# A change to a kernel

A Trainium2 kernel in raw Bass. Each change is traced through the code before it is run; then its result is given, and at the end why.

## The inputs

From the reference program:

~~~python
kernel_name = 'mk_perceiver_d1_seqx_r8_d3f6a2'
~~~

The reference program's inputs, by name, type and shape:

~~~text
x: float32 [1, 128, 512]
ctx_4096: float32 [1, 2048, 512]
mask_BxSxS2_ff0: float32 [1, 128, 2048]
L0_xattn_wq: float32 [512, 4096]
L0_xattn_wk: float32 [512, 1024]
L0_xattn_wv: float32 [512, 1024]
L0_xattn_wo: float32 [4096, 512]
L0_attn_in_proj_w: float32 [18560, 512]
L0_attn_conv_w: float32 [10240, 1, 4]
L0_attn_conv_b: float32 [10240]
L0_attn_dt_bias: float32 [128]
L0_attn_A_log: float32 [128]
L0_attn_D: float32 [128]
L0_attn_norm_weight: float32 [8192]
L0_attn_out_proj_w: float32 [512, 8192]
L0_ffn_weight_quantized: int32 [131072]
L0_ffn_weight_scales: float32 [512, 32]
L0_ffn_weight_zero_points: int32 [512, 32]
L0_ffn_bias: float32 [512]
~~~

## The kernel

This version passes the check below. Parts that the changes do not touch are left out, as marked.

~~~python
from contextlib import ExitStack
import numpy as np
import concourse.bass as bass
# ... lines 4 to 9 stand in the diff
X_AXIS = mybir.AxisListType.X
P = 128
DM = 512
KC = DM // P
SK = 2048
KB = SK // 512
KT = SK // P
G = 8
HG = 4
DH = 128
INTER = 8192
# ... lines 21 to 24 left out
MH = 128
# ... lines 26 to 29 left out
QG = 32
PAIRS = (slice(0, KC // 2), slice(KC // 2, KC))
# ... lines 32 to 37 stand in the diff
def at_least(eng, sem, count):
    if not isinstance(count, int) or count > 0:
        eng.wait_ge(sem, count)
def keep_wait_apart(eng):
    eng.nop(nofuse=True)
def build(nc, x, mask, ctx_t, rope_k_cos, rope_k_sin, rope_q_cos, rope_q_sin, wk, wv, wq, wo, w_dt, w_bc,
          w_hs, w_gate, w_out, conv_w, conv_b, dt_bias, a_log, d_skip, norm_w, q_packed, q_scale, q_zero,
          q_bias, out):
    with ExitStack() as whole:
        def sb(name, shape, dt=F32, scope=whole):
            return scope.enter_context(nc.sbuf_tensor(name, shape, dt))
# ... lines 49 to 56 left out
        ident = sb("ident", [P, P])
        ones = sb("ones", [P, P])
        ones_r = sb("ones_r", [P, P], F32R)
        ident_r = sb("ident_r", [P, P], F32R)
# ... lines 61 to 68 left out
        k_hi = sb("k_hi", [P, SK], F32R, attn)
        k_lo = sb("k_lo", [P, SK], F32R, attn)
        v_hi = sb("v_hi", [P, KT, DH], F32R, attn)
# ... lines 72 to 78 stand in the diff
        sb("rope_a_first", [P, 512], F32, third)
# ... lines 80 to 89 left out
        pt_hi = [pt_hi_01[:, 0, :], pt_hi_01[:, 1, :], pt_hi_2[:, :]]
        pt_lo = [pt_lo_01[:, 0, :], pt_lo_01[:, 1, :], pt_lo_2[:, :]]
# ... lines 92 to 97 left out
        wqo_raw = sb("wqo_raw", [P, KC, 512], F32, arriving)
# ... lines 99 to 104 left out
        cos_q = sb("cos_q", [P, DH // 2], F32, attn)
        sin_q = sb("sin_q", [P, DH // 2], F32, attn)
        block_max = sb("block_max", [P, HG, KB], F32, attn)
        neg_max = sb("neg_max", [P, HG], F32, attn)
        row_sum = sb("row_sum", [P, HG], F32, attn)
        inv_hi = sb("inv_hi", [P, HG], F32R, attn)
        inverse = sb("inverse", [P, HG], F32, attn)
# ... lines 112 to 118 left out
        output.close()
# ... lines 120 to 125 stand in the diff
        arriving = ExitStack()
        w_gate_sb = sb("w_gate_sb", [P, 2, KC, 512], F32, arriving)
        arriving.close()
# ... lines 129 to 131 left out
        w_dt_sb = sb("w_dt_sb", [P, KC, MH], F32, mam)
# ... lines 133 to 191 left out
        bank = [whole.enter_context(nc.psum_tensor(f"bank{i}", [P, 512], F32)) for i in range(8)]
        ring_a = bank[0:4]
        ring_b = bank[4:6]
        pv_bank, oq_bank = bank[6], bank[7]
        last_pv_bank = [pv_bank, ring_a[1]]
# ... lines 197 to 202 stand in the diff
        bc_bank = [bank[0], bank[2], bank[3], bank[4]]
# ... lines 204 to 207 left out
        def ygT_bank(t, c):
# ... lines 209 to 211 left out
                return bank[0]
# ... lines 213 to 236 stand in the diff
        block = whole.enter_context(nc.Block())
        @block.sync
        def _(sp):
            sp.dma_start(xres[:, :], x).then_inc(s["xres_ready"], 16)
            sp.dma_start(wk_raw[:, :, :], wk[0]).then_inc(s["wk_in"], 16)
            def load_context(b):
                sp.dma_start(ctx_raw[:, b, :, :], ctx_t[:, :, b * 512:(b + 1) * 512]).then_inc(ctx_in[b], 16)
            def load_rope_k(b):
                blk = slice(b * 512, (b + 1) * 512)
                sp.dma_start(cos_k[:, blk], rope_k_cos[:, blk]).then_inc(rope_k_in[b], 16)
                sp.dma_start(sin_k[:, blk], rope_k_sin[:, blk]).then_inc(rope_k_in[b], 16)
            for i, two in enumerate(PAIRS):
# ... lines 249 to 256 stand in the diff
            load_rope_k(1)
# ... lines 258 to 260 left out
            sp.dma_start(mask_sb[:, :], mask).then_inc(s["mask_in"], 16)
            sp.wait_ge(s["qproj_ready"], 1)
            sp.dma_start(wqo_raw[:, :, :], wq[1]).then_inc(s["wq_in"], 16)
            sp.wait_ge(s["kproj_ready"], KB)
# ... lines 265 to 281 stand in the diff
                sp.dma_start(decay[:, slot, :, :].rearrange("p h l -> p (h l)"),
                             decay_rows[c, :].partition_broadcast(P)).then_inc(decay_in[slot], 16)
            sp.wait_ge(s["vproj_ready"], KB * G)
            sp.dma_start(packed[:, :, :], q_packed).then_inc(s["dequant_in"], 16)
            sp.dma_start(scale_sb[:, :, :], q_scale).then_inc(s["dequant_in"], 16)
# ... lines 287 to 293 stand in the diff
            sp.dma_start(cb[:, :], conv_b).then_inc(s["small_in"], 16)
            sp.dma_start(nw[:, :], norm_w).then_inc(s["small_in"], 16)
# ... lines 296 to 299 left out
            sp.dma_start(bias_bc[:, :], q_bias.partition_broadcast(P)).then_inc(s["bias_in"], 16)
# ... lines 301 to 307 stand in the diff
                sp.dma_start(w_gate_sb[:, i, :, :], w_gate[i]).then_inc(gate_in[i], 16)
# ... lines 309 to 344 left out
        def _(pe):
            def pairs(dst, left_hi, left_lo, right_hi, right_lo, first, last):
                pe.matmul(dst, left_hi, right_hi, start=first, stop=False)
                pe.matmul(dst, left_hi, right_lo, start=False, stop=False)
                return pe.matmul(dst, left_lo, right_hi, start=False, stop=last)
# ... lines 350 to 361 left out
            def first_head(g):
                return isinstance(g, int) and g == 0
            def project_k_block(g, b):
                if b == 0:
                    pe.wait_ge(s["wk_lo_ready"], g + 1)
                if not first_head(g):
                    pe.wait_ge(s["scores_masked"], HG * KB * g - KB + b + 1)
                for c in range(KC):
                    if first_head(g):
                        pe.wait_ge(s["ctx_lo_ready"], 2 * b + c // 2 + 1 if b < 3 else 7)
                    last = pairs(ring_a[b][:, :], wk_hi[:, c, :], wk_lo[:, c, :],
                                 ctx_hi[:, c, b * 512:(b + 1) * 512], ctx_lo[:, c, b * 512:(b + 1) * 512],
                                 c == 0, c == KC - 1)
                last.then_inc(s["kproj_ready"], 1)
# ... lines 376 to 386 left out
            def transpose_q(g):
                pe.wait_ge(s["qrope_add"], g + 1)
                if not first_head(g):
                    pe.wait_ge(s["v_lo_ready"], KB * g - 1)
                for h in range(HG):
                    last = pe.transpose(ring_b[0][:, h * P:(h + 1) * P].bitcast(F32R),
                                        rope_a_r[:, 0, h * P:(h + 1) * P], ident_r[:, :])
                last.then_inc(s["qT_mm"], 1)
            def project_qk_and_first_v(g):
# ... lines 396 to 403 stand in the diff
                if b == 0:
                    pe.wait_ge(s["wv_lo_ready"], g + 1)
                if not first_head(g):
                    pe.wait_ge(s["krope_mul"], KB * g + b + 1)
                elif b == 2:
                    pe.wait_ge(s["krope_mul"], 1)
                elif b == 3:
                    pe.wait_ge(s["v_copied"], 1)
                dst = first_v_bank[b] if first_head(g) else ring_a[b]
                for c in range(KC):
                    last = pairs(dst[:, :], wv_hi[:, c, :], wv_lo[:, c, :],
                                 ctx_hi[:, c, b * 512:(b + 1) * 512], ctx_lo[:, c, b * 512:(b + 1) * 512],
                                 c == 0, c == KC - 1)
                last.then_inc(s["vproj_ready"], 1)
# ... lines 418 to 427 stand in the diff
                    dst = ring_b[b % 2][:, t * P:(t + 1) * P]
                    if first_head(g):
                        last = pe.transpose(dst, first_v[b][:, t * P:(t + 1) * P], ident[:, :])
# ... lines 431 to 433 left out
            def scores(g):
                pe.wait_ge(s["qT_lo_ready"], g + 1)
                for h in range(HG):
                    for b in range(KB):
                        j = KB * h + b
                        if h == 0:
                            if b < 2:
                                pe.wait_ge(s["xres_ready"], HG * g + 16 - HG + b + 1)
                            pe.wait_ge(s["k_lo_ready"], KB * g + b + 1)
                            pe.wait_ge(s["v_copied"], KB * g + b + 1)
                        else:
                            pe.wait_ge(s["scores_masked"], HG * KB * g + j - KB + 1)
                        pairs(ring_a[b][:, :], qT_hi[:, h, :], qT_lo[:, h, :], k_hi[:, b * 512:(b + 1) * 512],
# ... lines 447 to 483 stand in the diff
                    pe.wait_ge(s["probs_ready"], HG * (G - 1) + 2)
                    pe.wait_ge(s["v_lo_ready"], KB * G)
                elif u == HALF_STEPS:
                    pe.wait_ge(s["probs_ready"], HG * G - 1)
                    pe.wait_ge(s["last_exp"], KB)
                if u >= 2:
                    pe.wait_ge(s["pt_lo_ready"], KT * (G - 1) + u - 1)
# ... lines 491 to 495 left out
            def last_values(u):
                pair, step = u // HALF_STEPS, u % HALF_STEPS
# ... lines 498 to 502 left out
                if step == HALF_STEPS - 1:
                    last.then_inc(s["pv_ready"], 1)
            def last_project_out(pair, half):
                dst, cols = (oq_bank, bank[0])[half], HALVES[half]
                pe.wait_ge(s["attn_lo_ready"], G + pair)
                for h in (2 * pair, 2 * pair + 1):
# ... lines 509 to 515 stand in the diff
                        pe.wait_ge(s["scores_masked"], HG * KB * G - KB + 1)
# ... lines 517 to 523 stand in the diff
                        last_values(u - 2)
                last_values(KT - 2)
                pe.wait_ge(s["wo_lo_ready"], G)
# ... lines 527 to 532 left out
            def project_out(g):
                pe.wait_ge(s["wo_lo_ready"], g + 1)
                pe.wait_ge(s["attn_lo_ready"], g + 1)
                pe.wait_ge(s["inverse_ready"], g + 1)
                for h in range(HG):
# ... lines 538 to 544 stand in the diff
            project_q(0)
            project_k_block(0, 1)
            project_v_block(0, 0)
# ... lines 548 to 565 left out
            scores(G - 1)
            attend_last()
# ... lines 568 to 574 stand in the diff
            def project_transposed(dst, w, done):
# ... lines 576 to 603 left out
            def last_out(i, half):
# ... lines 605 to 608 left out
                if i == 0 and half == 0:
                    pe.wait_ge(s["out_added"], n)
                for t in range(4):
                    pe.wait_ge(s["ygT_lo_ready"], 4 * (2 * n + i) + t + 1)
# ... lines 613 to 619 stand in the diff
                at_least(pe, s["x_ready"], c)
                for t in range(4):
                    last = pe.transpose(bank[3][:, t * P:(t + 1) * P].bitcast(F32R), hsT_r[:, i, t, :], ident_r[:, :])
# ... lines 623 to 717 left out
            for dst, cols in zip((bank[5], bank[0]), HALVES):
# ... lines 719 to 722 left out
                last.then_inc(s["ffn_mm"], 1)
        @block.scalar
        def _(act):
            def wq_high(g):
                act.wait_ge(s["wq_in"], 16 * (g + 1))
                act.activation(wqo_hi[:, :, :], wqo_raw[:, :, :], ACT.Copy).then_inc(s["wq_hi_ready"], 1)
            def wo_high(g):
# ... lines 730 to 736 stand in the diff
                act.wait_ge(s["qT_mm"], g + 1)
                act.activation(qT_hi[:, :, :].rearrange("p h t -> p (h t)"), ring_b[0][:, :], ACT.Copy)\
# ... lines 739 to 743 left out
            def q_and_k_high(g):
                k_high(g, 0)
                q_high(g)
                k_high(g, 1)
# ... lines 748 to 756 stand in the diff
            def v_high(g, b):
                act.wait_ge(s["vT_mm"], KB * g + b + 1)
                act.activation(v_hi[:, 4 * b:4 * b + 4, :].rearrange("p t d -> p (t d)"), ring_b[b % 2][:, :],
                               ACT.Copy).then_inc(s["v_hi_ready"], 1)
            def v_rest(g):
                for b in range(KB - 1):
# ... lines 763 to 765 left out
                    if b + 2 < KB:
                        v_copy(g, b + 2)
            def last_exp_block(b):
# ... lines 769 to 803 stand in the diff
            act.wait_ge(first_ctx_in[0], 16)
# ... lines 805 to 837 left out
            act.activation(rope_b[:, 1, :], first_v_bank[KB - 1][:, :], ACT.Copy).then_inc(s["v_copied"], 1)
            v_high(0, 2)
# ... lines 840 to 860 stand in the diff
            act.wait_ge(s["dt_step"], 2)
            act.activation(dt_t[:, 1, :], dt_t[:, 0, :], ACT.Exp).then_inc(s["dt_act"], 1)
            act.wait_ge(s["dt_act"], 1)
            act.activation(dt_t[:, 2, :], dt_t[:, 1, :], ACT.Ln, bias=1.0).then_inc(s["dt_act"], 1)
            for i in range(BCC):
                act.wait_ge(s["bc_mm"], i + 1)
                for t in range(4):
                    tile = 4 * i + t
                    act.activation(bc_acc[:, tile, :], bc_bank[i][:, t * P:(t + 1) * P], ACT.Identity,
                                   bias=cb[:, INTER // P + tile:INTER // P + tile + 1],
                                   scale=cw[:, INTER // P + tile, 3:4]).then_inc(s["bc_tap"], 1)
# ... lines 872 to 893 left out
            def tap_step(n, i):
# ... lines 895 to 898 left out
                for t in range(4):
                    act.activation(conv[:, i, t, :], hs_bank(n, i)[:, t * P:(t + 1) * P], ACT.Identity,
                                   bias=cb[:, bass.ds(4 * c + t, 1)],
                                   scale=cw[:, bass.ds(4 * c + t, 1), 3:4].rearrange("p a b -> p (a b)"))\
# ... lines 903 to 910 left out
            def chunk_act(n, i, last_chunk):
# ... lines 912 to 941 left out
                for t in range(4):
                    act.activation((y_last_hi if last_chunk else y_gT_hi)[:, t, :], ygT_bank(t, c)[:, t * P:(t + 1) * P], ACT.Identity,
                                   scale=nw[:, bass.ds(4 * c + t, 1)]).then_inc(s["ygT_hi_ready"], 1)
# ... lines 945 to 971 left out
        def _(dve):
# ... lines 973 to 984 left out
            def k_rotate(g, b):
                blk, slot = slice(b * 512, (b + 1) * 512), (b + 1) % 2
                dve.wait_ge(s["kproj_ready"], KB * g + b + 1)
                if b == 0 and not (isinstance(g, int) and g == 0):
                    dve.wait_ge(s["k_lo_ready"], KB * g)
                    dve.wait_ge(s["vT_mm"], KB * g)
                if b == 1:
                    dve.wait_ge(s["qT_mm"], g + 1)
                if b >= 2:
                    dve.wait_ge(s["k_lo_ready"], KB * g + b - 1)
                dve.tensor_tensor(rope_a[:, slot, :], ring_a[b][:, :], cos_k[:, blk], ALU.mult)
                dve.tensor_tensor(rope_b[0:64, slot, :], ring_a[b][64:128, :], sin_k[64:128, blk], ALU.mult)
                dve.tensor_tensor(rope_b[64:128, slot, :], ring_a[b][0:64, :], sin_k[0:64, blk], ALU.mult)\
                    .then_inc(s["krope_mul"], 1)
                dve.wait_ge(s["krope_mul"], KB * g + b + 1)
                dve.tensor_tensor(rope_a[:, slot, :], rope_a[:, slot, :], rope_b[:, slot, :], ALU.add)\
                    .then_inc(s["krope_add"], 1)
            def q_rotate(g):
# ... lines 1003 to 1010 left out
                dve.tensor_tensor(qb[:, :, 1, :], q[:, :, 0, :], sin, ALU.mult).then_inc(s["qrope_mul"], 1)
# ... lines 1012 to 1014 left out
            def q_low(g):
                dve.wait_ge(s["qT_hi_ready"], g + 1)
# ... lines 1017 to 1028 stand in the diff
                dve.tensor_tensor(v_lo[:, 4 * b:4 * b + 4, :].rearrange("p t d -> p (t d)"), ring_b[b % 2][:, :],
                                  v_hi[:, 4 * b:4 * b + 4, :].rearrange("p t d -> p (t d)").bitcast(F32),
                                  ALU.subtract).then_inc(s["v_lo_ready"], 1)
            def row_max(g, h):
                dve.wait_ge(s["scores_masked"], HG * KB * g + KB * (h + 1))
                dve.tensor_reduce(neg_max[:, h:h + 1], block_max[:, h, :], X_AXIS, ALU.max, negate=True)\
                    .then_inc(s["neg_max_ready"], 1)
# ... lines 1036 to 1042 stand in the diff
                            out=probs[:, h, b * 512:(b + 1) * 512], in0=ring_a[b][:, :],
                            in1=mask_sb[:, b * 512:(b + 1) * 512], scale=1.0, scalar=LOWEST, op0=ALU.add, op1=ALU.max,
                            accum_out=block_max[:, h, b:b + 1]).then_inc(s["scores_masked"], 1)
# ... lines 1046 to 1064 left out
            def last_sums_step(t):
                if t == 2:
                    dve.wait_ge(s["probs_ready"], HG * G - 1)
                    last_invert(first_three, G)
                if t == 3:
                    last_split_inverse(first_three, 1)
                if t == 5:
                    last_diagonal(last_diag_hi, first_three, inv_sum)
                if t == 6:
                    dve.wait_ge(s["inv_lo_ready"], 1)
                    last_diagonal(last_diag_lo, first_three, inv_lo)
                if t == 8:
                    dve.wait_ge(s["last_exp"], KB)
                    dve.tensor_reduce(row_sum[:, fourth], block_max[:, HG - 1, :], X_AXIS, ALU.add)\
                        .then_inc(s["last_sum_ready"], 1)
                    dve.wait_ge(s["last_sum_ready"], 1)
                    last_invert(fourth, G + 1)
                if t == 9:
                    last_split_inverse(fourth, 2)
                if t == 10:
                    last_diagonal(last_diag_hi, fourth, inv_sum)
                    dve.wait_ge(s["inv_lo_ready"], 2)
                    last_diagonal(last_diag_lo, fourth, inv_lo).then_inc(s["diag_ready"], 1)
# ... lines 1088 to 1094 stand in the diff
                two = slice(2 * pair, 2 * pair + 2)
                dve.wait_ge(s["attn_hi_ready"], G + pair)
                dve.tensor_tensor(attn_lo[:, two, :].rearrange("p h t -> p (h t)"),
                                  probs[:, 1, 256 * pair:256 * (pair + 1)],
                                  attn_hi[:, two, :].rearrange("p h t -> p (h t)").bitcast(F32), ALU.subtract)\
                    .then_inc(s["attn_lo_ready"], 1)
            def inverse_sums(g):
                dve.wait_ge(s["probs_ready"], HG * (g + 1))
# ... lines 1103 to 1122 stand in the diff
                dve.scalar_tensor_tensor(xres[:, :], head_out_bank[h][:, :], inverse[:, h:h + 1], xres[:, :], ALU.mult,
                                         ALU.add).then_inc(s["xres_ready"], 1)
# ... lines 1125 to 1129 left out
            dve.wait_ge(s["xres_ready"], 16)
# ... lines 1131 to 1133 left out
            def ctx_low(b, i, pieces=slice(0, KC)):
                dve.wait_ge(s["ctx_hi_ready"], i)
                dve.tensor_tensor(ctx_lo[:, pieces, b * 512:(b + 1) * 512], ctx_raw[:, b, pieces, :],
# ... lines 1137 to 1143 stand in the diff
            dve.tensor_tensor(qx_lo[:, :, :].rearrange("p c t -> p (c t)"), oq_bank[:, :],
                              qx_hi[:, :, :].rearrange("p c t -> p (c t)").bitcast(F32), ALU.subtract)\
                .then_inc(s["qx_lo_ready"], 1)
            ctx_low(0, 2, PAIRS[1])
            for two, high, low in zip(PAIRS, ("first_wq_hi", "wq_hi_ready"), ("first_wq_lo", "wq_lo_ready")):
                dve.wait_ge(s[high], 1)
                dve.tensor_tensor(wqo_lo[:, two, :], wqo_raw[:, two, :], wqo_hi[:, two, :].bitcast(F32), ALU.subtract)\
# ... lines 1151 to 1157 stand in the diff
            first_k_rotate(0)
# ... lines 1159 to 1165 left out
            v_low(0, 2)
# ... lines 1167 to 1173 stand in the diff
                v_low(g + 1, 1)
# ... lines 1175 to 1178 left out
            def low_digits():
                dve.wait_ge(s["dequant_in"], 48)
# ... lines 1181 to 1185 left out
            def subtract_zeros(rows):
                dve.wait_ge(s["digits_ready"], 2)
                for o in rows:
                    dve.tensor_tensor(levels[:, o, :].rearrange("p (g k) -> p g k", g=QG),
                                      digits[:, o, :, :].rearrange("p (g k) two -> p g (k two)", g=QG),
# ... lines 1191 to 1209 stand in the diff
            dve.scalar_tensor_tensor(dt_t[:, 0, :], dt_x[:, :], -1.0, dt_x[:, :], ALU.mult, ALU.min)\
# ... lines 1211 to 1260 left out
            def scale_weights(rows):
                dve.wait_ge(s["digits_off"], KC)
                for o in rows:
                    last = dve.tensor_tensor(weights[:, o, :].rearrange("p (g k) -> p g k", g=QG),
# ... lines 1265 to 1356 left out
            scale_weights(range(KC // 2, KC))
# ... lines 1358 to 1364 stand in the diff
            dve.wait_ge(s["norm_stats"], 6)
            dve.bn_aggr(mean_var[:, :], stats[:, :, :].rearrange("p a b -> p (a b)")).then_inc(s["norm_agg"], 1)
            dve.wait_ge(s["norm_agg"], 3)
            dve.tensor_scalar(xn[:, :], xres[:, :], mean_var[:, 0:1], None, ALU.subtract).then_inc(s["xn_ready"], 1)
            dve.wait_ge(s["xn_ready"], 3)
            dve.wait_ge(s["bias_in"], 16)
            dve.tensor_tensor(xres[:, :], xres[:, :], bias_bc[:, :], ALU.add).then_inc(s["ffn_bias"], 1)
# ... lines 1372 to 1379 left out
        def _(pool):
# ... lines 1381 to 1403 left out
            def wqo_low(hi_ready, done, g):
                pool.wait_ge(hi_ready, g + 1)
                pool.tensor_tensor(wqo_lo[:, :, :], wqo_raw[:, :, :], wqo_hi[:, :, :].bitcast(F32), ALU.subtract)\
                    .then_inc(done, 1)
# ... lines 1408 to 1418 stand in the diff
            k_low(0)
            with pool.Fori(1, G) as g:
# ... lines 1421 to 1541 left out
~~~

## The check

Each version is built for the chip and then run in the instruction-level simulator with its race detector on. The run must end, and the outputs must be finite and agree with the reference within bounds. A version can fail by a data race, a semaphore race, a deadlock, NaN or inf, wrong values, a read of memory that it has not written, or a refusal by the build. The simulator fills memory that was never written with NaN and refuses most reads of bytes that still belong to an earlier tile. The race detector takes semaphore waits and drains, with what follows from them, as order. Queue order serves between TensorE's matmuls and transposes, except in the row-tile case below; on another engine it does not order a compute instruction's write after an earlier compute instruction's read, whatever the distance. It also counts as data races, when nothing orders them, two engines on one PSUM bank and 32-partition quadrant, reads included; two matmuls from different row tiles of one tiling mode into one bank and quadrant; and two Pool instructions in which different Q7 cores both read or both write the same 16 partitions, the cores being counted from each operand's start partition. A wait on an engine's compute instruction covers its earlier compute instructions. Most reads of SBUF or PSUM bytes last written under another tensor's name are refused, padding included.

## Change 1, to the kernel above

~~~diff
--- before.py
+++ after.py
@@ -4,6 +4,7 @@
 from concourse import mybir
 F32 = mybir.dt.float32
 F32R = mybir.dt.float32r
+F16 = mybir.dt.float16
 I32 = mybir.dt.int32
 ALU = mybir.AluOpType
 ACT = mybir.ActivationFunctionType
@@ -32,6 +33,7 @@
 HALF_STEPS = KT // 2
 HALVES = (slice(0, DM // 2), slice(DM // 2, DM))
 EPS = 1e-5
+HALF_SCALE = 2.0 ** 15
 LOWEST = -3.4028234663852886e38
 SUM_STEPS = (1, 3)
 LAST_SPREAD = 12
@@ -72,7 +74,13 @@
         v_lo = sb("v_lo", [P, KT, DH], F32R, attn)
         cos_k = sb("cos_k", [P, SK], F32, attn)
         sin_k = sb("sin_k", [P, SK], F32, attn)
+        under_mask = ExitStack()
+        high_23 = sb("high_23", [P, 2, SK], F16, under_mask)
+        under_mask.close()
         mask_sb = sb("mask_sb", [P, SK], F32, attn)
+        under_parts = ExitStack()
+        high_01 = sb("high_01", [P, 2, SK], F16, under_parts)
+        under_parts.close()
         pt_hi_01 = sb("pt_hi_01", [P, 2, 512], F32R, attn)
         pt_lo_01 = sb("pt_lo_01", [P, 2, 512], F32R, attn)
         third = ExitStack()
@@ -120,6 +128,9 @@
         turned = ExitStack()
         probs_r = sb("probs_r", [P, HG, SK], F32R, turned)
         turned.close()
+        in_halves = ExitStack()
+        halves = sb("halves", [P, HG, 2, SK], F16, in_halves)
+        in_halves.close()
         probs = sb("probs", [P, HG, SK], F32, attn)
         attn.close()
         mam = ExitStack()
@@ -197,6 +208,7 @@
         last_diag_hi, last_diag_lo = wk_hi[:, :, :], wk_lo[:, :, :]
         first_v_bank = [bank[6], oq_bank, ring_a[0], bank[6]]
         first_v = [ctx_raw[:, b, 0, :] for b in range(KB - 1)]
+        high_half = [high_01[:, 0, :], high_01[:, 1, :], high_23[:, 0, :], high_23[:, 1, :]]
         head_out_bank = [ring_a[0], ring_a[1], pv_bank, oq_bank]
         inv_sum, inv_lo = oq_bank[:, 0:HG], oq_bank[:, HG:2 * HG]
         dt_bank = bank[1]
@@ -213,24 +225,25 @@
             return bank[3] if isinstance(c, int) and c == CH - 1 and t >= 2 else bank[4]
         def hs_bank(n, i):
             return bank[6] if isinstance(n, int) and n == 0 and i == 1 else bank[0]
-        names = """consts_ready ones_r_ready ident_r_ready mask_in tables_in bias_in wk_in wv_in
+        names = """consts_ready rounded_ready mask_in bias_in wk_in wv_in
             wq_in wo_in out_stored xres_half_added norm_stats norm_agg norm_eps norm_rstd xn_ready xnT_mm xnT_ready
             qx_hi_ready qx_lo_ready first_wq_hi first_wq_lo wq_hi_ready wq_lo_ready wo_hi_ready wo_lo_ready
             attn_hi_ready attn_lo_ready ctx_hi_ready ctx_lo_ready wk_hi_ready wk_lo_ready wv_hi_ready wv_lo_ready
             kproj_ready krope_mul krope_add k_hi_ready k_lo_ready qproj_ready qrope_mul qrope_add qT_mm qT_hi_ready
             qT_lo_ready vproj_ready v_copied vT_mm v_hi_ready v_lo_ready scores_ready scores_masked neg_max_ready
-            probs_ready pT_mm pt_hi_ready pt_lo_ready pv_ready inv_sum_ready inv_hi_ready inv_lo_ready diag_ready
-            bcast_mm bcast_ready attn_out_ready oproj_ready xres_ready small_in dequant_in dt_in gate_in0 gate_in1
+            probs_ready high_half_ready low_half_ready turned_high pv_step pT_mm pt_hi_ready pt_lo_ready pv_ready inv_sum_ready inv_hi_ready inv_lo_ready diag_ready
+            bcast_mm bcast_ready attn_out_ready oproj_ready xres_ready small_in dequant_in gate_in0 gate_in1
             hs_in0 hs_in1 bc_in0 bc_in1 wout_in0 wout_in1 dt_mm dt_step dt_act neg_a first_step_zero second_hs_copied tap_product a_dt_ready bc_mm bc_tap bc_tap_added bc_conv
             bc_act_ready aT_mm step_decay_ready decay_rows_stored decay_in0 decay_in1 same_step_ready scan_ready g_mm
             digits_ready digits_off weights_ready wT_mm wT_ready hs_mm hs_tap hs_conv hs_act hsT_mm x_ready m_ready
             gate_mm gate_act y_mm y_sum y_gated square_ready xnT_hi_ready xnT_lo_ready gate_hi_ready gate_lo_ready
             first_gate_lo wout_hi_ready wout_lo_ready ygT_mm ygT_hi_ready ygT_lo_ready out_mm ms_sum
-            ms_eps_ready scale_ready out_added ffn_mm ffn_bias ffn_added o_half_mm out_half_mm last_exp last_gate_lo
+            ms_eps_ready scale_ready out_added ffn_mm ffn_bias ffn_added half_mm last_exp last_gate_lo
             last_sum_ready inverse_ready""".split()
         s = {n: whole.enter_context(nc.semaphore(n)) for n in names}
         first_ctx_in = [whole.enter_context(nc.semaphore(f"first_ctx_in{i}")) for i in range(2)]
-        ctx_in = [whole.enter_context(nc.semaphore(f"ctx_in{b}")) for b in range(KB)]
+        ctx_in = [None] + [whole.enter_context(nc.semaphore(f"ctx_in{b}")) for b in range(1, KB)]
+        turned_low = [whole.enter_context(nc.semaphore(f"turned_low{i}")) for i in range(2)]
         rope_k_in = [whole.enter_context(nc.semaphore(f"rope_k_in{b}")) for b in range(KB)]
         gate_in, hs_in, bc_in, wout_in, decay_in = ([s[f"{n}{i}"] for i in range(2)]
                                                     for n in ("gate_in", "hs_in", "bc_in", "wout_in", "decay_in"))
@@ -249,8 +262,8 @@
                 sp.dma_start(ctx_raw[:, 0, two, :], ctx_t[:, two, 0:512]).then_inc(first_ctx_in[i], 16)
             sp.dma_start(wqo_raw[:, :, :], wq[0]).then_inc(s["wq_in"], 16)
             load_context(1)
-            sp.dma_start(cos_q[:, :], rope_q_cos).then_inc(s["tables_in"], 16)
-            sp.dma_start(sin_q[:, :], rope_q_sin).then_inc(s["tables_in"], 16)
+            sp.dma_start(cos_q[:, :], rope_q_cos).then_inc(rope_k_in[0], 16)
+            sp.dma_start(sin_q[:, :], rope_q_sin).then_inc(rope_k_in[0], 16)
             load_rope_k(0)
             sp.dma_start(wv_raw[:, :, :], wv[0]).then_inc(s["wv_in"], 16)
             load_context(2)
@@ -265,17 +278,43 @@
             sp.dma_start(wk_raw[:, :, :], wk[1]).then_inc(s["wk_in"], 16)
             sp.wait_ge(s["vproj_ready"], KB)
             sp.dma_start(wv_raw[:, :, :], wv[1]).then_inc(s["wv_in"], 16)
+            def turn_low(g, h):
+                sp.wait_ge(s["low_half_ready"], HG * g + h + 1)
+                keep_wait_apart(sp)
+                sp.dma_start_transpose(halves[:, h, 1, :].rearrange("p (t q) -> p t q", q=P), halves[:, h, 0, :])\
+                    .then_inc(turned_low[h % 2], 16)
+            def turn_high(g, h):
+                sp.wait_ge(turned_low[h % 2], 32 * g + 16 * (h // 2 + 1))
+                keep_wait_apart(sp)
+                sp.dma_start_transpose(halves[:, h, 0, :].rearrange("p (t q) -> p t q", q=P), high_half[h])\
+                    .then_inc(s["turned_high"], 16)
+            def reload_mask(g):
+                sp.wait_ge(s["turned_high"], 16 * HG * (g + 1))
+                sp.dma_start(mask_sb[:, :], mask).then_inc(s["mask_in"], 16)
+            def turn_first_heads(g):
+                turn_low(g, 0)
+                turn_low(g, 1)
+                sp.wait_ge(s["qproj_ready"], g + 2)
+                sp.dma_start(wqo_raw[:, :, :], wo[g]).then_inc(s["wo_in"], 16)
+                turn_high(g, 0)
+                turn_high(g, 1)
+                turn_low(g, 2)
+                turn_high(g, 2)
+            def turn_last_head(g):
+                turn_low(g, 3)
+                turn_high(g, 3)
+                reload_mask(g)
             with sp.Fori(2, G) as g:
-                sp.wait_ge(s["qproj_ready"], g)
-                sp.dma_start(wqo_raw[:, :, :], wo[g - 2]).then_inc(s["wo_in"], 16)
+                turn_first_heads(g - 2)
                 sp.wait_ge(s["kproj_ready"], KB * g)
                 sp.dma_start(wk_raw[:, :, :], wk[g]).then_inc(s["wk_in"], 16)
+                turn_last_head(g - 2)
                 sp.wait_ge(s["vproj_ready"], KB * g)
                 sp.dma_start(wv_raw[:, :, :], wv[g]).then_inc(s["wv_in"], 16)
                 sp.wait_ge(s["oproj_ready"], HG * (g - 1))
                 sp.dma_start(wqo_raw[:, :, :], wq[g]).then_inc(s["wq_in"], 16)
-            sp.wait_ge(s["qproj_ready"], G)
-            sp.dma_start(wqo_raw[:, :, :], wo[G - 2]).then_inc(s["wo_in"], 16)
+            turn_first_heads(G - 2)
+            turn_last_head(G - 2)
             sp.wait_ge(s["oproj_ready"], HG * (G - 1))
             sp.dma_start(wqo_raw[:, :, :], wo[G - 1]).then_inc(s["wo_in"], 16)
             def load_decay(c, slot):
@@ -287,7 +326,7 @@
             sp.dma_start(zero_sb[:, :, :], q_zero).then_inc(s["dequant_in"], 16)
             for i in range(2):
                 sp.dma_start(w_gate_sb[:, i, :, :], w_bc[i]).then_inc(gate_in[i], 16)
-            sp.dma_start(w_dt_sb[:, :, :], w_dt).then_inc(s["dt_in"], 16)
+            sp.dma_start(w_dt_sb[:, :, :], w_dt).then_inc(s["small_in"], 16)
             for dst, src in ((dtb_bc, dt_bias), (alog_bc, a_log), (d_bc, d_skip)):
                 sp.dma_start(dst[:, :], src.partition_broadcast(P)).then_inc(s["small_in"], 16)
             sp.dma_start(cw[:, :, :], conv_w).then_inc(s["small_in"], 16)
@@ -301,7 +340,7 @@
             sp.wait_ge(s["scores_ready"], HG * KB * G)
             for i in range(2):
                 if i == 1:
-                    sp.wait_ge(s["pv_ready"], G + 1)
+                    sp.wait_ge(s["pv_ready"], 2)
                 sp.dma_start(w_bc_sb[:, i, :, :], w_bc[2 + i]).then_inc(bc_in[i], 16)
             for i in range(2):
                 sp.wait_ge(s["bc_mm"], i + 1)
@@ -396,8 +435,8 @@
                 project_k_block(g, 0)
                 project_q(g)
                 project_k_block(g, 1)
+                project_k_block(g, 2)
                 transpose_q(g)
-                project_k_block(g, 2)
                 project_k_block(g, 3)
                 project_v_block(g, 0)
             def project_v_block(g, b):
@@ -418,10 +457,7 @@
             def transpose_v_block(g, b):
                 pe.wait_ge(s["v_copied"], KB * g + b + 1)
                 if b == 0:
-                    if first_head(g):
-                        pe.wait_ge(s["qT_lo_ready"], 1)
-                    else:
-                        pe.wait_ge(s["pt_lo_ready"], KT * g)
+                    pe.wait_ge(s["qT_lo_ready"], g + 1)
                 if b >= 2:
                     pe.wait_ge(s["v_lo_ready"], KB * g + b - 1)
                 for t in range(4):
@@ -447,37 +483,19 @@
                               k_lo[:, b * 512:(b + 1) * 512], True, True).then_inc(s["scores_ready"], 1)
                     if h == 0:
                         transpose_v_block(g, KB - 1)
-            def transpose_probs(g, t):
-                if t == 0:
-                    pe.wait_ge(s["probs_ready"], HG * (g + 1))
-                    pe.wait_ge(s["v_lo_ready"], KB * (g + 1))
-                else:
-                    if t >= 2:
-                        pe.wait_ge(s["pt_lo_ready"], KT * g + t - 1)
-                for h in range(HG):
-                    last = pe.transpose(ring_b[(t + 1) % 2][:, h * P:(h + 1) * P].bitcast(F32R),
-                                        probs_r[:, h, t * P:(t + 1) * P], ident_r[:, :])
-                last.then_inc(s["pT_mm"], 1)
             def spread_inverse_sums(hi, lo):
                 pe.matmul(oq_bank[:, :].rearrange("p (h t) -> p h t", h=HG), ones_r[:, :], hi, start=True, stop=False)
                 pe.matmul(oq_bank[:, :].rearrange("p (h t) -> p h t", h=HG), ones_r[:, :], lo, start=False, stop=True)\
                     .then_inc(s["bcast_mm"], 1)
             def attend(g):
-                for t in range(KT + 2):
-                    if t == 1:
-                        pe.wait_ge(s["qT_lo_ready"], g + 2)
-                    if t == 2:
-                        project_v_block(g + 1, 1)
-                    if t < KT:
-                        transpose_probs(g, t)
-                    if t == KT + 1:
-                        project_v_block(g + 1, 2)
-                    if t >= 2:
-                        j = t - 2
-                        pe.wait_ge(s["pt_lo_ready"], KT * g + j + 1)
-                        last = pairs(pv_bank[:, :], v_hi[:, j, :], v_lo[:, j, :], pt_hi[j % 3], pt_lo[j % 3],
-                                     j == 0, j == KT - 1)
-                last.then_inc(s["pv_ready"], 1)
+                project_v_block(g + 1, 1)
+                project_v_block(g + 1, 2)
+                pe.wait_ge(s["v_lo_ready"], KB * (g + 1))
+                for t in range(KT):
+                    pe.wait_ge(s["pt_hi_ready"], KT * g + t + 1)
+                    pe.wait_ge(s["pt_lo_ready"], KT * g + t + 1)
+                    pairs(pv_bank[:, :], v_hi[:, t, :], v_lo[:, t, :], pt_hi[t % 3], pt_lo[t % 3], t == 0, t == KT - 1)\
+                        .then_inc(s["pv_step"], 1)
             def last_transpose(u):
                 pair, tile = u // HALF_STEPS, 2 * (u % HALF_STEPS)
                 if u == 0:
@@ -509,7 +527,7 @@
                     last = pairs(dst[:, 0:DM // 2], attn_hi[:, h, :], attn_lo[:, h, :], wqo_hi[:, h, cols],
                                  wqo_lo[:, h, cols], h == 0, h == HG - 1)
                 if pair == 1:
-                    last.then_inc(s["o_half_mm"], 1)
+                    last.then_inc(s["half_mm"], 1)
             def attend_last():
                 for u in range(KT):
                     if u == 2:
@@ -517,7 +535,7 @@
                         turn_identity(16, ring_a[0])
                     last_transpose(u)
                     if u == LAST_SPREAD:
-                        pe.wait_ge(s["ones_r_ready"], 1)
+                        pe.wait_ge(s["rounded_ready"], 1)
                         pe.wait_ge(s["diag_ready"], 1)
                         spread_inverse_sums(last_diag_hi, last_diag_lo)
                     if u >= 2:
@@ -538,7 +556,7 @@
                     pairs(head_out_bank[h][:, :], attn_hi[:, h, :], attn_lo[:, h, :], wqo_hi[:, h, :],
                           wqo_lo[:, h, :], True, True).then_inc(s["oproj_ready"], 1)
             pe.wait_ge(s["consts_ready"], 3)
-            pe.wait_ge(s["ident_r_ready"], 1)
+            pe.wait_ge(s["rounded_ready"], 2)
             transpose_norm(1)
             turn_identity(14, bank[4])
             project_k_block(0, 0)
@@ -568,7 +586,7 @@
             transpose_norm(2)
             turn_identity(6, bank[4])
             pe.wait_ge(s["xnT_ready"], 1)
-            pe.wait_ge(s["dt_in"], 16)
+            pe.wait_ge(s["small_in"], 112)
             for c in range(KC):
                 last = pe.matmul(dt_bank[:, 0:MH], xnT[:, c, :], w_dt_sb[:, c, :], start=c == 0, stop=c == KC - 1)
             last.then_inc(s["dt_mm"], 1)
@@ -613,7 +631,7 @@
                     last = pairs(dst[:, 0:DM // 2], hi[:, t, :], lo[:, t, :], w_out_hi[:, i, t, cols],
                                  w_out_lo[:, i, t, cols], i == 0 and t == 0, i == 1 and t == 3)
                 if i == 1:
-                    last.then_inc(s["out_half_mm"], 1)
+                    last.then_inc(s["half_mm"], 1)
             def transpose_hs(n, i):
                 c = 2 * n + i
                 pe.wait_ge(s["hs_act"], c + 1)
@@ -730,7 +748,7 @@
                 act.wait_ge(s["wo_in"], 16 * (g + 1))
                 act.activation(wqo_hi[:, :, :], wqo_raw[:, :, :], ACT.Copy).then_inc(s["wo_hi_ready"], 1)
             def attn_high(g):
-                act.wait_ge(s["pv_ready"], g + 1)
+                act.wait_ge(s["pv_step"], KT * (g + 1))
                 act.activation(attn_hi[:, :, :].rearrange("p h t -> p (h t)"), pv_bank[:, :], ACT.Copy)\
                     .then_inc(s["attn_hi_ready"], 1)
             def q_high(g):
@@ -748,9 +766,36 @@
                 wo_high(g - 1)
                 k_high(g, 2)
                 k_high(g, 3)
+            def exps_and_halves(g):
+                for h in range(HG):
+                    act.wait_ge(s["neg_max_ready"], HG * g + h + 1)
+                    act.activation(probs[:, h, :], probs[:, h, :], ACT.Exp, bias=neg_max[:, h:h + 1],
+                                   accum_out=row_sum[:, h:h + 1]).then_inc(s["probs_ready"], 1)
+                    act.wait_ge(s["probs_ready"], HG * g + h + 1)
+                    if h == 2:
+                        act.wait_ge(s["scores_masked"], HG * KB * (g + 1))
+                    act.activation(high_half[h], probs[:, h, :], ACT.Copy, scale=HALF_SCALE)\
+                        .then_inc(s["high_half_ready"], 1)
+            def turned_high_parts(g):
+                for t in range(KT):
+                    if t == 0:
+                        act.wait_ge(s["turned_high"], 16 * HG * (g + 1))
+                    if t == 2:
+                        act.wait_ge(s["k_lo_ready"], KB * (g + 2))
+                    if t >= 3:
+                        act.wait_ge(s["pv_step"], KT * g + t - 2)
+                    act.activation(pt_hi[t % 3].rearrange("p (h q) -> p h q", h=HG), halves[:, :, 0, t * P:(t + 1) * P],
+                                   ACT.Copy).then_inc(s["pt_hi_ready"], 1)
+                    if t == SUM_STEPS[1]:
+                        act.wait_ge(s["inv_sum_ready"], g + 1)
+                        act.activation(inverse[:, :], inv_sum, ACT.Copy, scale=1.0 / HALF_SCALE)\
+                            .then_inc(s["inverse_ready"], 1)
+                v_copy(g + 1, 1)
             def v_copy(g, b):
                 act.wait_ge(s["vproj_ready"], KB * g + max(b, 2 * (b % 2)) + 1)
                 act.wait_ge(s["krope_add"], KB * g + KB)
+                if b == 1:
+                    act.wait_ge(s["pv_step"], KT * g - 1)
                 if b >= 2:
                     act.wait_ge(s["vT_mm"], KB * g + b - 1)
                 act.activation(rope_b[:, b % 2, :], ring_a[b][:, :], ACT.Copy).then_inc(s["v_copied"], 1)
@@ -769,35 +814,30 @@
                 h, blk = HG - 1, slice(b * 512, (b + 1) * 512)
                 act.activation(probs[:, h, blk], probs[:, h, blk], ACT.Exp, bias=neg_max[:, h:h + 1],
                                accum_out=block_max[:, h, b:b + 1]).then_inc(s["last_exp"], 1)
-            def exps(g, last_head):
-                for h in range(HG - last_head):
-                    act.wait_ge(s["neg_max_ready"], HG * g + h + 1)
+            def last_exps():
+                for h in range(HG - 1):
+                    act.wait_ge(s["neg_max_ready"], HG * (G - 1) + h + 1)
                     act.activation(probs[:, h, :], probs[:, h, :], ACT.Exp, bias=neg_max[:, h:h + 1],
                                    accum_out=row_sum[:, h:h + 1]).then_inc(s["probs_ready"], 1)
             def last_attn_high(pair):
                 act.wait_ge(s["attn_out_ready"], pair + 1)
                 act.activation(attn_hi[:, 2 * pair:2 * pair + 2, :].rearrange("p h t -> p (h t)"),
                                probs[:, 1, 256 * pair:256 * (pair + 1)], ACT.Copy).then_inc(s["attn_hi_ready"], 1)
-            def pt_high(g, last_head):
-                for t in range(KT):
-                    if t == 2:
-                        act.wait_ge(s["k_lo_ready"], KB * (g + (1 if last_head else 2)))
-                    if last_head and t % 2 == 1 and t // 2 < KB:
-                        if t == 1:
+            def last_pt_high():
+                for u in range(KT):
+                    if u == 2:
+                        act.wait_ge(s["k_lo_ready"], KB * G)
+                    if u % 2 == 1 and u // 2 < KB:
+                        if u == 1:
                             act.wait_ge(s["neg_max_ready"], HG * G)
-                        last_exp_block(t // 2)
-                    act.wait_ge(s["pT_mm"], KT * g + t + 1)
-                    act.activation(pt_hi[t % 3], ring_b[(t + 1) % 2][:, :], ACT.Copy).then_inc(s["pt_hi_ready"], 1)
-                    if not last_head and t == SUM_STEPS[1]:
-                        act.wait_ge(s["inv_sum_ready"], g + 1)
-                        act.activation(inverse[:, :], inv_sum, ACT.Copy).then_inc(s["inverse_ready"], 1)
-                    if last_head and t == LAST_SPREAD:
+                        last_exp_block(u // 2)
+                    act.wait_ge(s["pT_mm"], u + 1)
+                    act.activation(pt_hi[u % 3], ring_b[(u + 1) % 2][:, :], ACT.Copy).then_inc(s["pt_hi_ready"], 1)
+                    if u == LAST_SPREAD:
                         act.wait_ge(s["bcast_mm"], 1)
                         act.activation(probs[:, 2, 0:512], oq_bank[:, :], ACT.Copy).then_inc(s["bcast_ready"], 1)
-                    if last_head and t == KT - 2:
+                    if u == KT - 2:
                         last_attn_high(0)
-                if not last_head:
-                    v_copy(g + 1, 1)
             def ctx_high(b, pieces=slice(0, KC)):
                 act.activation(ctx_hi[:, pieces, b * 512:(b + 1) * 512], ctx_raw[:, b, pieces, :], ACT.Copy)\
                     .then_inc(s["ctx_hi_ready"], 1)
@@ -840,21 +880,21 @@
             with act.Fori(0, G - 1) as g:
                 v_high(g, KB - 1)
                 wq_high(g + 1)
-                exps(g, False)
+                exps_and_halves(g)
                 q_and_k_high(g + 1)
                 v_copy(g + 1, 0)
-                pt_high(g, False)
+                turned_high_parts(g)
                 v_rest(g + 1)
             v_high(G - 1, KB - 1)
-            exps(G - 1, True)
-            pt_high(G - 1, True)
+            last_exps()
+            last_pt_high()
             last_attn_high(1)
             act.wait_ge(s["xnT_mm"], 2)
             act.activation(xnT[:, :, :].rearrange("p c t -> p (c t)"), oq_bank[:, :], ACT.Copy)\
                 .then_inc(s["xnT_ready"], 1)
             act.wait_ge(s["xnT_ready"], 1)
             act.activation(xnT_hi[:, :, :], xnT[:, :, :], ACT.Copy).then_inc(s["xnT_hi_ready"], 1)
-            act.wait_ge(s["small_in"], 96)
+            act.wait_ge(s["small_in"], 112)
             act.activation(alog_bc[:, :], alog_bc[:, :], ACT.Exp).then_inc(s["neg_a"], 1)
             act.activation(same_step_bank[:, :].rearrange("p (h l) -> p h l", h=4),
                            ident[:, :].unsqueeze(1).broadcast_to([P, 4, P]), ACT.Copy).then_inc(s["same_step_ready"], 1)
@@ -1017,12 +1057,20 @@
                 dve.tensor_tensor(qT_lo[:, :, :].rearrange("p h t -> p (h t)"), ring_b[0][:, :],
                                   qT_hi[:, :, :].rearrange("p h t -> p (h t)").bitcast(F32), ALU.subtract)\
                     .then_inc(s["qT_lo_ready"], 1)
+            def low_half(g, h):
+                dve.wait_ge(s["high_half_ready"], HG * g + h + 1)
+                dve.scalar_tensor_tensor(halves[:, h, 0, :], probs[:, h, :], HALF_SCALE, high_half[h], ALU.mult,
+                                         ALU.subtract).then_inc(s["low_half_ready"], 1)
             def q_and_k(g):
+                low_half(g - 1, 0)
+                low_half(g - 1, 1)
                 k_rotate(g, 0)
                 q_rotate(g)
+                low_half(g - 1, 2)
                 k_rotate(g, 1)
+                low_half(g - 1, 3)
+                k_rotate(g, 2)
                 q_low(g)
-                k_rotate(g, 2)
                 k_rotate(g, 3)
             def v_low(g, b):
                 dve.wait_ge(s["v_hi_ready"], KB * g + b + 1)
@@ -1036,7 +1084,7 @@
             def mask_scores(g):
                 for h in range(HG):
                     for b in range(KB):
-                        dve.wait_ge(s["mask_in"], 16)
+                        dve.wait_ge(s["mask_in"], 16 * (g + 1))
                         dve.wait_ge(s["scores_ready"], HG * KB * g + KB * h + b + 1)
                         keep_wait_apart(dve)
                         dve.tensor_tensor_reduce(
@@ -1088,7 +1136,7 @@
             def last_scale_out(pair):
                 two = slice(256 * pair, 256 * (pair + 1))
                 dve.wait_ge(s["bcast_ready"], 1)
-                dve.wait_ge(s["pv_ready"], G + pair)
+                dve.wait_ge(s["pv_ready"], 1 + pair)
                 dve.tensor_tensor(probs[:, 1, two], last_pv_bank[pair][:, 0:DM // 2], probs[:, 2, two], ALU.mult)\
                     .then_inc(s["attn_out_ready"], 1)
             def last_attn_low(pair):
@@ -1103,20 +1151,28 @@
                 if not (isinstance(g, int) and g == 0):
                     dve.wait_ge(s["qT_mm"], g + 2)
                 dve.reciprocal(inv_sum, row_sum[:, :]).then_inc(s["inv_sum_ready"], 1)
-            def pt_low(g, last_head):
+            def turned_low_parts(g):
                 for t in range(KT):
-                    dve.wait_ge(s["pt_hi_ready"], KT * g + t + 1)
+                    if t == 0:
+                        for low in turned_low:
+                            dve.wait_ge(low, 32 * (g + 1))
+                        dve.wait_ge(s["turned_high"], 16 * HG * (g + 1))
+                    if t >= 3:
+                        dve.wait_ge(s["pv_step"], KT * g + t - 2)
+                    dve.tensor_copy(pt_lo[t % 3].rearrange("p (h q) -> p h q", h=HG), halves[:, :, 1, t * P:(t + 1) * P])\
+                        .then_inc(s["pt_lo_ready"], 1)
+                    if t == SUM_STEPS[0]:
+                        inverse_sums(g)
+            def last_pt_low():
+                for t in range(KT):
+                    dve.wait_ge(s["pt_hi_ready"], KT * (G - 1) + t + 1)
                     dve.tensor_tensor(pt_lo[t % 3], ring_b[(t + 1) % 2][:, :], pt_hi[t % 3].bitcast(F32), ALU.subtract)\
                         .then_inc(s["pt_lo_ready"], 1)
-                    if last_head:
-                        last_sums_step(t)
-                        if t == KT - 3:
-                            last_scale_out(0)
-                        if t == KT - 2:
-                            last_attn_low(0)
-                        continue
-                    if t == SUM_STEPS[0]:
-                        inverse_sums(g)
+                    last_sums_step(t)
+                    if t == KT - 3:
+                        last_scale_out(0)
+                    if t == KT - 2:
+                        last_attn_low(0)
             def add_head(g, h):
                 dve.wait_ge(s["oproj_ready"], HG * g + h + 1)
                 dve.wait_ge(s["xres_ready"], 16 + HG * g + h)
@@ -1137,7 +1193,7 @@
                                   ctx_hi[:, pieces, b * 512:(b + 1) * 512].bitcast(F32), ALU.subtract)\
                     .then_inc(s["ctx_lo_ready"], 1)
             def first_k_rotate(b):
-                dve.wait_ge(rope_k_in[b], 32)
+                dve.wait_ge(rope_k_in[b], 64 if b == 0 else 32)
                 k_rotate(0, b)
             ctx_low(0, 1, PAIRS[0])
             dve.wait_ge(s["qx_hi_ready"], 1)
@@ -1151,7 +1207,7 @@
                     .then_inc(s[low], 1)
             ctx_low(1, 3, PAIRS[0])
             ctx_low(1, 4, PAIRS[1])
-            dve.wait_ge(s["tables_in"], 32)
+            dve.wait_ge(rope_k_in[0], 64)
             q_rotate(0)
             ctx_low(2, 5, PAIRS[0])
             ctx_low(2, 6, PAIRS[1])
@@ -1167,7 +1223,7 @@
             with dve.Fori(0, G - 1) as g:
                 mask_scores(g)
                 q_and_k(g + 1)
-                pt_low(g, False)
+                turned_low_parts(g)
                 attn_low(g)
                 v_low(g + 1, 0)
                 add_head(g, 0)
@@ -1191,19 +1247,19 @@
                                       zero_sb[:, o, :].unsqueeze(2).broadcast_to([P, QG, DM // QG]), ALU.subtract)\
                         .then_inc(s["digits_off"], 1)
             mask_scores(G - 1)
-            pt_low(G - 1, True)
+            last_pt_low()
             last_scale_out(1)
             last_attn_low(1)
             for half, src in enumerate((oq_bank, bank[0])):
                 cols = HALVES[half]
-                dve.wait_ge(s["o_half_mm"], half + 1)
+                dve.wait_ge(s["half_mm"], half + 1)
                 dve.tensor_tensor(xres[:, cols], xres[:, cols], src[:, 0:DM // 2], ALU.add)\
                     .then_inc(s["xres_half_added"], 1)
                 half_stats(2, half)
             layer_norm(2, low_digits)
             high_digits()
             subtract_zeros(range(KC))
-            dve.wait_ge(s["small_in"], 96)
+            dve.wait_ge(s["small_in"], 112)
             dve.wait_ge(s["dt_mm"], 1)
             dve.tensor_tensor(dt_x[:, :], dt_bank[:, 0:MH], dtb_bc[:, :], ALU.add).then_inc(s["dt_step"], 1)
             dve.wait_ge(s["dt_step"], 1)
@@ -1358,7 +1414,7 @@
             dve.wait_ge(s["scale_ready"], CH // 2)
             for half, src in enumerate((bank[6], bank[0])):
                 cols = HALVES[half]
-                dve.wait_ge(s["out_half_mm"], half + 1)
+                dve.wait_ge(s["half_mm"], half + 3)
                 dve.scalar_tensor_tensor(xres[:, cols], src[:, 0:DM // 2], group_scale[:, 0:1], xres[:, cols],
                                          ALU.mult, ALU.add).then_inc(s["xres_half_added"], 1)
                 half_stats(3, half)
@@ -1408,11 +1464,11 @@
             pool.memset(half_neg[:, :], -0.5).then_inc(s["consts_ready"], 1)
             pool.memset(ones[:, :], 1.0).then_inc(s["consts_ready"], 1)
             pool.wait_ge(s["consts_ready"], 2)
-            pool.tensor_copy(ones_r[:, :], ones[:, :]).then_inc(s["ones_r_ready"], 1)
+            pool.tensor_copy(ones_r[:, :], ones[:, :]).then_inc(s["rounded_ready"], 1)
             pool.affine_select(out=ident[:, :], in_=ones[:, :], compare_op=ALU.is_equal, fill=0.0, base=0,
                                pattern=[[-1, P]], channel_multiplier=1).then_inc(s["consts_ready"], 1)
             pool.wait_ge(s["consts_ready"], 3)
-            pool.tensor_copy(ident_r[:, :], ident[:, :]).then_inc(s["ident_r_ready"], 1)
+            pool.tensor_copy(ident_r[:, :], ident[:, :]).then_inc(s["rounded_ready"], 1)
             norm_scale(1)
             split_wk(0)
             split_wv(0)
~~~

### Trace

1. Hunks in order.
- F16 and HALF_SCALE constants are added.
- high_23 is placed under mask_sb, high_01 under pt_hi_01/pt_lo_01, and halves under probs.
- Semaphores: ones_r/ident_r become rounded_ready; tables_in folds into rope_k_in[0]; dt_in folds into small_in; the two half sems become half_mm; turned_low, turned_high, pv_step, high_half_ready and low_half_ready are new.
- SP gets transposing DMAs, a mask reload and a new loop order.
- PE: transpose_q moves after k block 2; transpose_probs goes; attend is rewritten; pv_ready becomes last-head only.
- ACT: exps_and_halves, turned_high_parts, a v_copy wait, last_* forms.
- DVE: low_half, a new q_and_k order, turned_low_parts, mask and count changes.

2. Sizes. high_23 is 2·2048·2 = 8192 bytes, and so is mask_sb. high_01 is 8192 bytes; pt_hi_01 plus pt_lo_01 are 4096+4096. halves holds 2·2048·2 = 8192 bytes per head, as probs does. All three overlays fit, with no growth.

3. Merged counts. small_in now has w_dt, three broadcasts, cw, cb, nw: 7·16 = 112, matching every wait shown. rope_k_in[0] gets four DMAs, and both waits ask 64, the full sum. half_mm reaches 2 after attention, so "half + 3" asks 3 and 4. rounded_ready: ones_r is first, and ident_r follows `pool.wait_ge(s["consts_ready"], 3)`, whose affine_select covers ones_r; PE waits 2 early. ctx_in[0] is None, and block 0 uses first_ctx_in. These close by count.

4. Halves, head 0, h=0. ACT Exp increments probs_ready, ACT waits 1 and writes high_01[0] as fp16(p·32768). The largest value is 32768, inside fp16. DVE waits high_half_ready 1 and writes halves[0,0] from probs; output byte 2i never passes input byte 4i, and two tensor inputs leave no 2-port mode. SP waits low_half_ready 1 and transposes into halves[0,1], whose bytes DVE has finished reading. turn_high waits turned_low[0] ≥ 16, so the source halves[0,0] is free. Each write has its wait.

5. Can different increments meet one turned_low wait? SP issues low0, low1, high0 (tl0 ≥ 32g+16), high1 (tl1 ≥ 32g+16), low2, high2 (tl0 ≥ 32g+32), low3, high3. Only one unfinished low per semaphore exists at a wait. turned_high is read only at 64(g+1), the full sum, and reload_mask waits it before SP goes on. All transposes come from SP, one stream; the Trainium skill warns about two. The dtype is 2-byte, destination SBUF, 128 partitions. No semaphore race appears.

6. Mask overlay. ACT writes high_23 for h=2 after `scores_masked ≥ HG*KB*(g+1)`, so the last mask read is done. reload follows turned_high, which follows the low halves. mask_in is 16 at start and 16(g+2) after reload g; mask_scores(g) asks 16(g+1); head G-1=7 asks 128 after seven reloads: 16+112. The full 8192 bytes return under mask_sb's name.

7. Overlay high_01, head g. Earlier PE reads of pt_hi/pt_lo (g-1) precede scores(g) on PE; neg_max_ready follows scores_ready, so ACT's write is ordered. Back again, pt writes at t=0 and t=1 wait turned_high 64(g+1) on both engines, after DMA reads, and DVE reads came before turn_low. For t≥3, pv_step ≥ 16g+t-2 means step t-3, the same slot, is complete: t=3 asks step 0, t=15 asks step 12. PE waits both pt counts at each step. This closes.

8. Slot 2. The removed DVE wait on pt_hi_ready had carried ACT's `k_lo_ready ≥ KB*(g+2)` at t=2. Can pt_lo[2] now overwrite a rope buffer that Pool still reads? The allocations are in lines left out. The k_low input for block 2 is ordered only before ACT's pt_hi[2] write. The new `pv_step ≥ KT*g - 1` in v_copy(b=1) shows that a slot-2 part shares bytes with rope_b[:,1]: it asks step 14, the last slot-2 step. If pt_lo_2 is that part, its prior reader is DVE's add of block 2, and k_rotate 3 waits krope_mul of a later DVE instruction, which covers it. If pt_lo_2 lay on rope_a slot 1, Pool's read would be open. The printed lines do not show the latter.

9. v_copy(g+1,1) now finds vproj early, since PE does blocks 1 and 2 first; the pv_step wait 16(g+1)-1 replaces the order lost. v_copy(0,1) is not in the printed path. Banks: v block 1 and 2 write ring_a[1], ring_a[2] after krope_mul 2 and 3 of head g+1. ring_b[0] is reused by transpose_v 0 after qT_lo_ready g+1. inv_sum in oq_bank waits qT_mm g+2, after q_rotate read it; PE is on bank 6.

10. Deadlock. DVE k_rotate(g+1,1) needs transpose_q(g+1), which needs k block 2 (scores_masked and weights only) and qrope_add, already issued. low_half 2 stands after q_rotate, and SP's turn_low 2 waits for it. SP's wo load waits qproj_ready g+2, reachable from wq loaded earlier; ACT's wo_high needs only that. wk[g] waits kproj of head g-1, whose block 3 has no tie to turn_last. wv[g] waits all v blocks, after turn_last has been issued. q_low after k_rotate 2 needs q_high, which follows k_high 0. No cycle.

11. Reuse of probs. mask_scores(g+1) waits scores_ready(g+1), behind attend(g), which waited both pt counts; so DVE's and ACT's halves reads are done. Every byte is rewritten under probs before Exp.

12. Values. High plus low keeps about 22 bits; pv is scaled by 2^15, and inverse takes 1/HALF_SCALE. The last head uses unscaled probs with its own sums. Last counts: pT_mm starts at 0 and ACT asks u+1; pv_ready asks 1 and 2, SP asks 2; pt counts keep KT*(G-1). They agree.

13. The forecast is a pass. The riskiest access is DVE's write of pt_lo[2] at t=2, closed by the krope_mul wait if it lies on rope_b slot 1; the unseen placement is the main doubt, followed by the build's acceptance of the three-dimensional transpose destination.

Verdict before the run: it passes the check (chance of passing: 72 in 100).

### Result

The version passed the check. It also gave the right result on a Trainium2 chip.

## Why change 1 passed

A near version deadlocked:

~~~text
DeadlockException: Deadlock detected!
simulate(): machine quiescent with 66 timeline(s) still parked — deadlock:
  core 0 I-1335: parked on SemWait { wait: SyncWait { sync_type: semaphore, id: 177, ant_name: Some("bc_in1"), wait_mode: sem_ge_imm, wait_value: Some(16), wait_reg: None }, receive_overhead_ns: 29 }
  core 0 I-208: parked on SemWait { wait: SyncWait { sync_type: semaphore, id: 160, ant_name: Some("pv_ready"), wait_mode: sem_ge_imm, wait_value: Some(9), wait_reg: None }, receive_overhead_ns: 0 }
[cut]
~~~

From that version to this one:

~~~diff
--- before.py
+++ after.py
@@ -341,5 +341,5 @@
             for i in range(2):
                 if i == 1:
-                    sp.wait_ge(s["pv_ready"], G + 1)
+                    sp.wait_ge(s["pv_ready"], 2)
                 sp.dma_start(w_bc_sb[:, i, :, :], w_bc[2 + i]).then_inc(bc_in[i], 16)
             for i in range(2):
~~~

The easiest break is a count whose producers the change moved. Before, `attend` ended with `last.then_inc(s["pv_ready"], 1)` for heads 0 to 6, giving 7, and `last_values` adds one at the end of each of its two pairs: 9, which is `G + 1`. Now `attend` increments only `pv_step`, so `pv_ready` stops at 2. Every wait had to move. `attn_high` asks `pv_step` for `KT * (g + 1)`, `last_scale_out` asks `pv_ready` for `1 + pair`, and SP asks for 2 before loading `w_bc_sb` slot 1.

The near version differs only in that SP line, still `G + 1`. Its message shows I-208 parked on `pv_ready` with wait_value 9, which nothing can reach. The second load of that loop is then never issued, and I-1335 stays parked on `bc_in1` for 16. The passing kernel before the change could use 9 because `attend` supplied the other 7.

The deciding rule comes from code and message: a threshold must not exceed the increments that remain. The new overlays hold through counted waits: `turned_high` at its full count `16 * HG * (g + 1)` before ACT and DVE read the turned halves or the mask is reloaded, and `pv_step` at `KT * g + t - 2` before a part slot is reused.

The trace in hindsight. The forecast was right. Step 12 decided it for the near version's fault: it notes "pv_ready asks 1 and 2, SP asks 2", and the code gives two increments, though the step does not list them. Steps 4 to 7 close the overlays and the reload; 16+112 = 128 recounts correctly. Step 8 rested on left-out allocations and on a guess about where `pt_lo_2` lies; the pass shows no race reported there but does not print the placement. Step 13's doubt about the three-dimensional transpose destination is settled: the build accepted it, and the chip run gave the right result.

To carry over. When a change moves some of a semaphore's increments to another semaphore, recount the total that remains and compare it with every wait on that name, including waits on distant queues that only gate a later load.
